# A change to a kernel

A Trainium2 kernel in raw Bass for eight cores. Each change is traced through the code before it is run; then its result is given, and at the end why.

## The inputs

The reference program's inputs, by name, type and shape, before any split over the cores:

~~~text
L0_attn_x: float32 [8, 512, 128]
L0_attn_w_qkv: float32 [384, 128]
L0_attn_w_proj: float32 [128, 128]
L0_attn_b_proj: float32 [128]
L0_ffn_Wr: float32 [128, 8]
L0_ffn_br: float32 [8]
L0_ffn_W1: float32 [8, 128, 128]
L0_ffn_b1: float32 [8, 128]
L0_ffn_W2: float32 [8, 128, 128]
L0_ffn_b2: float32 [8, 128]
L1_attn_Wq: float32 [128, 128]
L1_attn_bq: float32 [128]
L1_attn_Wk: float32 [128, 128]
L1_attn_bk: float32 [128]
L1_attn_Wv: float32 [128, 128]
L1_attn_bv: float32 [128]
L1_attn_Wo: float32 [128, 128]
L1_attn_bo: float32 [128]
L1_ffn_w_gate: float32 [352, 128]
L1_ffn_w_up: float32 [352, 128]
L1_ffn_w_down: float32 [128, 352]
~~~

## The kernel

This version passes the check below. Parts that the changes do not touch are left out, as marked.

~~~python
from contextlib import ExitStack
import concourse.bass as bass
from concourse import mybir
CORES = 8
P = 128
T, D = 512, 128
NT = T // P
H, DH = 16, 8
HG = 4
G = H // HG
E = 8
CAP = CORES * T // E
I = 352
IP = 384
IC = IP // P
BLOCK = 16
U = H * NT
LAG = 26
PVLAG = 2
HALF = T // 2
PAIR = 2
S_RING, RING = 2, 3
P_RING = 4
ROWS = 64
HP = H // 2
QPART = (0, 0, 0, 1, 1, 2)
KPART = (0, 1, 2, 0, 1, 0)
ROW_ORDER = (0, 1, 3, 4, 5, 2)
FIRST_ROW_ORDER = (0, 3, 5, 1, 4, 2)
NEG = len(QPART)
ROW_LOADS = NEG + 1
SQUARE = 32
EPS = 1e-5
BIG = -3.0e38
F32, BF16 = mybir.dt.float32, mybir.dt.bfloat16
I32, U32 = mybir.dt.int32, mybir.dt.uint32
ALU = mybir.AluOpType
ACT = mybir.ActivationFunctionType
X = mybir.AxisListType.X
OWN, LAST = 0, CORES
UNITS = range(CORES + 1)
START = [n * U for n in range(CORES)] + [(CORES + 3) * U]
ATTENTION = [(at + 16 * g, (kind, g)) for g in range(G) for at, kind in (
    (15, "negsplit"), (19, "neg"), (44, "o"), (46, "osum"), (48, "oscale"))] + [(98, ("oback",)), (100, ("proj",))]
PREPARE = [
    (-72, ("load",)), (-60, ("stats", 0)), (-58, ("ln", 0)), (-52, ("xT", 0)), (-48, ("q",)), (-45, ("qsplit",)),
    (-43, ("k",)), (-40, ("ksplit",)), (-24, ("v",)), (-18, ("xb",)),
] + [(-33 + 7 * g, ("rows", g)) for g in range(G)]
ROUTE = [(102, ("stats", 2)), (104, ("ln", 2)), (113, ("xT", 2)), (117, ("logits",)), (119, ("top",)),
         (121, ("argmax",)), (123, ("tally",))]
EXPERTS = [(122, ("gate",)), (124, ("maskT",)), (124, ("xg",)), (128, ("xgT",))]
EXPERTS += [(U * (2 + e // 4) + (6, 26, 43, 57)[e % 4], ("h", e)) for e in range(E)]
YSTEP = (U * 4 + 6, U * 4 + 43, (LAST - 1) * U + 101, (LAST - 1) * U + 101)
EXPERTS += [(YSTEP[t], ("y", t)) for t in range(NT)]
EXPERTS += [(YSTEP[t] + (13 if t > 1 else 1), ("gated", t)) for t in range(NT)]
PREPARE_LAST = [
    (-60, ("count",)), (-59, ("x2",)), (-43, ("stats", 1)), (-42, ("ln", 1)), (-38, ("xT", 1)), (-36, ("k",)),
    (-35, ("q",)), (-34, ("qsplit",)), (-34, ("ksplit",)), (-31, ("v",)), (-30, ("xb",)),
] + [(-33, ("rows", g)) for g in range(G)]
GATED = [
    (107, ("stats", 3)), (108, ("ln", 3)), (109, ("xmax",)), (110, ("fqx",)), (111, ("fmx",)), (120, ("xqT",)),
    (122, ("silu", 0)), (122, ("up", 0)), (123, ("silu", 1)), (123, ("up", 1)), (124, ("hid", 0)), (125, ("hid", 1)),
    (126, ("hmax", 0)), (127, ("silu", 2)), (127, ("up", 2)), (128, ("hscale", 0)), (129, ("silu", 3)),
    (129, ("up", 3)), (130, ("hrec", 0)), (131, ("hid", 2)), (132, ("hlow", 0)), (133, ("fqh", 0)), (134, ("hid", 3)),
    (135, ("hmax", 1)), (136, ("hmagic", 0)), (137, ("fmh", 0)), (138, ("hscale", 1)), (139, ("hrec", 1)),
    (140, ("hlow", 1)), (141, ("fqh", 1)), (142, ("hmagic", 1)), (143, ("fmh", 1)), (144, ("hqT", 0)),
    (145, ("hqT", 1)), (147, ("hqT", 2)), (148, ("hqT", 3)), (149, ("down", 0)), (150, ("down", 1)),
]
WEIGHTS = [(65, ("wscale",)), (67, ("wval",)), (78, ("wmagic",)), (80, ("wround",)), (103, ("wT", 0)), (118, ("wT", 1)),
           (122, ("wT", 2))]
LATER = [(22, ("loads", 0)), (38, ("loads", 1)), (U + 6, ("biases", 0)), (2 * U + 6, ("biases", 1)),
         (3 * U + 6, ("biases", 2)), (4 * U + 6, ("biases", 3)), (5 * U + 6, ("raw",)), (5 * U + 40, ("place",))]
WARM = {
    OWN: [(-57, ("warm", 14, "consts")), (-23, ("warm", 30, "v"))],
    LAST - 1: [(99, ("warm", 5, "turned")), (112, ("warm", 4, "rstd2")), (114, ("warm", 3, "xn2")),
               (118, ("warm", 5, "logits"))],
    LAST: [(-59, ("warm", 7, "count")), (-43, ("warm", 5, "stats1")), (-39, ("warm", 4, "rstd1")),
           (99, ("warm", 5, "turned")), (107, ("warm", 5, "summed")), (108, ("warm", 5, "var3")),
           (108, ("warm", 5, "rstd3")), (111, ("warm", 5, "xrec")), (112, ("warm", 7, "xm")), (121, ("warm", 3, "xq")),
           (130, ("warm", 5, "hamax0")), (133, ("warm", 5, "hrec0")), (135, ("warm", 5, "hamax1")),
           (140, ("warm", 5, "hrec1")), (141, ("warm", 5, "hv1")), (143, ("warm", 5, "hm1"))],
}
def pieces_of(unit):
    if unit == OWN + 1:
        return sorted([(-START[unit] - 32, ("load",))] + ATTENTION + PREPARE[1:] + ROUTE, key=lambda s: s[0])
    return (ATTENTION + (PREPARE_LAST + GATED if unit == LAST else PREPARE + ROUTE)
            + (EXPERTS + LATER if unit == OWN else []) + (WEIGHTS if unit == LAST - 1 else []) + WARM.get(unit, []))
SCHEDULE = sorted(((START[unit] + at, piece, unit) for unit in UNITS for at, piece in pieces_of(unit)),
                  key=lambda s: s[0])
STEPS = range(SCHEDULE[0][0], SCHEDULE[-1][0] + 1)
AT_STEP = {step: [] for step in STEPS}
for _at, _piece, _unit in SCHEDULE:
    AT_STEP[_at].append((_piece, _unit))
FILLING = ("neg", "proj", "xT", "q", "k", "v", "logits", "count", "maskT", "xgT", "h", "y", "xqT",
           "silu", "up", "hqT", "down", "wT")
BANKS = RING + S_RING * PAIR
def tile_at(step, lag):
    for unit in UNITS:
        if 0 <= step - lag - START[unit] < U:
            return unit, step - lag - START[unit]
    return None
def banks():
    of, turn, wide = {}, 0, 0
    for step in STEPS:
        at = tile_at(step, LAG)
        if at and at[1] % PAIR == 0:
            for n in range(PAIR):
                of[("turned", at[1] + n), at[0]] = turn % RING
                turn += 1
        for piece, unit in AT_STEP[step]:
            if piece[0] in FILLING:
                if tile_at(step, 0):
                    of[piece, unit] = turn % RING
                    turn += 1
                elif tile_at(step, LAG):
                    of[piece, unit] = RING + wide % (BANKS - RING)
                    wide += 1
                else:
                    of[piece, unit] = wide % BANKS
                    wide += 1
    return of
BANK = banks()
SOURCE = {("h", 0): ("xgT",), ("y", 0): ("h", E - 1), ("silu", 0): ("xqT",), ("down", 0): ("hqT", 1),
          ("down", 1): ("hqT", NT - 1), ("logits",): ("xT", 2)}
XN_READER, _last = {}, None
for _, _piece, _unit in SCHEDULE:
    if _piece[0] == "ln" and _last:
        XN_READER[_piece, _unit] = _last
    if _piece[0] == "xT":
        _last = _piece, _unit
def layer_of(unit):
    return int(unit == LAST)
def columns_at(step):
    found = []
    for half in range(2):
        at = tile_at(step, LAG + PVLAG + 2 * half)
        if at and at[1] % HG == HG - 1:
            whole = tile_at(step - 2 * half, 0) is not None
            if not (whole and half):
                found.append((at[0], at[1] // HG, slice(HALF * half, T if whole else HALF * (half + 1))))
    return found
def pair_place(unit, u):
    return (unit * U + u) // PAIR % S_RING
def vector_does(step, piece, unit):
    return (tile_at(step, 0) is None and (step > 0 or unit == OWN)
            and (piece, unit) not in ((("ksplit",), LAST), (("fqh", 0), LAST), (("fmh", 0), LAST)))
def scalar_rounds(step, unit):
    return tile_at(step, 0) is None and (step > 0 or unit == OWN)
def ordinals():
    n, of = {}, {}
    def event(kind, *key):
        of[(kind,) + key] = n.get(kind, 0)
        n[kind] = n.get(kind, 0) + 1
    for step in STEPS:
        if at := tile_at(step, 0):
            if at[1] % PAIR == 0:
                event("pair", at[0], at[1] // PAIR)
        if (at := tile_at(step, LAG)) and at[1] % PAIR == 0:
            for u in range(at[1], at[1] + PAIR):
                event(("fill", BANK[("turned", u), at[0]]), ("turned", u), at[0])
        for unit, block, cols in columns_at(step):
            if cols.stop == T:
                event("block", unit, block)
        for piece, unit in AT_STEP[step]:
            if (piece, unit) in BANK:
                event(("fill", BANK[piece, unit]), piece, unit)
            event(("piece", piece), unit)
# ... lines 168 to 172 left out
ORDINAL = ordinals()
def upto(kind, *at):
    return ORDINAL[(kind,) + at] + 1
def times(piece, unit):
    return ORDINAL[("piece", piece), unit] + 1
def fills(piece, unit):
    return ORDINAL[("fill", BANK[piece, unit]), piece, unit] + 1
def two_layers(nc, x, wq0, wk0, wv0, wp0, bp0, wr, br, w1, b1, w2, b2,
               wq1, bq1, wk1, bk1, wv1, bv1, wo1, bo1, wg, wu, wd, earlier, out):
    with ExitStack() as ctx:
        def sb(name, shape, dt=F32):
            return ctx.enter_context(nc.sbuf_tensor(name, shape, dt))
        def sem(name):
            return ctx.enter_context(nc.semaphore(name))
# ... lines 187 to 189 left out
        before = sb("before", [P, P], BF16)
# ... lines 191 to 218 left out
        negmax = sb("negmax", [P, 2, U])
        negrest = sb("negrest", [P, 2, 2, NT])
        negparts = sb("negparts", [P, P], BF16)
        negparts_by_part = negparts[:, 0:HG * 3 * NT].rearrange("p (a h n t) -> p n a h t", a=2, h=2, n=3)
# ... lines 223 to 235 left out
        stats = sb("stats", [P, NT, 6])
# ... lines 237 to 262 left out
        xamax, xscale, xrec = (sb(f"x{n}", [P, NT * D // BLOCK]) for n in ("amax", "scale", "rec"))
# ... lines 264 to 267 left out
        hid, hqT = (hidden[:, at:at + n * w].rearrange("p (n w) -> p n w", n=n)
                    for at, n, w in ((0, NT, I), (NT * I, NT, IP)))
        hamax, hscale, hrec = (sb(f"h{n}", [P, NT, I // BLOCK]) for n in ("amax", "scale", "rec"))
        xv = hidden[:, 0:T].rearrange("p (t d) -> p t d", t=NT)
        xm = hm.rearrange("p n w -> p (n w)")[:, 0:T].rearrange("p (t d) -> p t d", t=NT)
        raw, wval, wmagic = (sb(name, [P, 3, IP])[:] for name in ("raw", "wval", "wmagic"))
        wgrid = wval
        def bank(name, *n):
            return ctx.enter_context(nc.psum_tensor(name, [P, *n, T], F32))
# ... lines 277 to 297 left out
        max_done = sem("max_done")
# ... lines 299 to 306 left out
        negparts_ready = sem("negparts_ready")
        neg_rows = [sem(f"neg_rows{n}") for n in range(HG)]
# ... lines 309 to 337 left out
        SCALE = (float(DH) ** -0.5, float(D) ** -0.5)
        N_FIRST, N_CONSTS = 3, 6
# ... lines 340 to 350 left out
        def rows_in(unit):
            return 16 * (ROW_LOADS * (unit // 2 + 1) - 1)
        def by_group(w, g):
            return w.rearrange("k (d g b a) -> k g a d b", g=G, b=2, a=2)[:, g]
        def norm_of(n, unit):
            return (x0, x2, x1_own if unit == OWN else x1, x3)[n]
        def bcast(m, n):
            return m.unsqueeze(len(m.shape)).to_broadcast(list(m.shape) + [n])
        def blocks(m, d):
            return m.rearrange("p t (b k) -> p t b k", k=BLOCK)
        def wait_copied(engine, piece, unit):
            engine.wait_ge(copied[BANK[piece, unit]], fills(piece, unit))
        def wait_filled(engine, piece, unit):
            engine.wait_ge(filled[BANK[piece, unit]], fills(piece, unit))
        def wait_bank_free(engine, piece, unit):
            if fills(piece, unit) > 1:
                engine.wait_ge(copied[BANK[piece, unit]], fills(piece, unit) - 1)
        def split_in_three(engine, op, part, src, rest, done, first=True):
            if first:
                op.tensor_tensor(part(0), src, one[:].to_broadcast(list(src.shape)), ALU.mult).then_inc(done, 1)
                engine.drain()
            op.tensor_tensor(rest, src, part(0), ALU.subtract)
            second_and_third(engine, op, part, rest, done)
        def second_and_third(engine, op, part, rest, done):
            engine.drain()
            op.tensor_scalar(part(1), rest, 1.0, 0.0, ALU.mult, ALU.add).then_inc(done, 1)
            engine.drain()
            op.tensor_tensor(part(2), rest, part(1), ALU.subtract).then_inc(done, 1)
        def round_to_grid(engine, op, val, magic):
            op.tensor_tensor(val, val, magic, ALU.add)
            engine.drain()
            op.tensor_tensor(val, val, magic, ALU.subtract)
            engine.drain()
        def elementwise(engine, op, step, piece, unit):
# ... lines 385 to 416 left out
            if kind == "xb":
# ... lines 418 to 421 left out
                if unit >= 2:
                    wait_copied(engine, ("proj",), unit - 2)
                layer = layer_of(unit)
                op.tensor_tensor(xb[unit % 2][:], norm_of(layer, unit)[:],
# ... lines 426 to 446 left out
            if kind == "fmh":
# ... lines 448 to 450 left out
                for t in range(ts.start, ts.stop):
                    op.tensor_tensor(blocks(hq[:, t:t + 1, 0:I], I), blocks(hid[:, t:t + 1, :], I),
                                     bcast(hscale[:, t:t + 1, :], BLOCK), ALU.mult).then_inc(hq_ready[piece[1]], 1)
        block = ctx.enter_context(nc.Block())
        @block.sync
        def _(sp):
            for step in STEPS:
                for piece, unit in AT_STEP[step]:
# ... lines 459 to 479 left out
                    if kind == "rows":
# ... lines 481 to 485 left out
                        if unit >= 2 and g == 0:
                            wait_filled(sp, ("turned", U - 1), unit - 2)
                        if at := tile_at(step, 0):
                            sp.wait_ge(max_done, upto("pair", at[0], at[1] // PAIR))
                        of_group = slice(2 * g, 2 * g + 2)
                        source = slice(32 * g, 32 * (g + 1))
                        for n in FIRST_ROW_ORDER if unit == OWN else ROW_ORDER:
                            sp.wait_ge(parts_ready[0], 3 * unit + QPART[n] + 1)
                            sp.wait_ge(parts_ready[1], 3 * unit + KPART[n] + 1)
                            q_and_k = slice(QPART[n], 3 + KPART[n] + 1, 3 + KPART[n] - QPART[n])
                            sp.dma_start(qkx[slot][n::8, of_group, :, :], parts[source, q_and_k, :])\
                              .then_inc(qk_rows[slot][g], 16)
                        if unit >= 2:
                            sp.dma_start(qkx[slot][NEG::8, of_group, 0, :], zeros[source, :])\
                              .then_inc(qk_rows[slot][g], 16)
                    if kind == "neg":
                        g = piece[1]
                        wait_copied(sp, piece, unit)
                        for a in range(2):
                            first = ROWS * a + NEG
                            for h in range(2):
                                at = 3 * NT * (2 * a + h)
                                sp.dma_start(qx[slot][first:first + 8 * 3:8, 2 * g + h, :],
                                             negT[at:at + 3 * NT, :]).then_inc(neg_rows[2 * a + h], 16)
            for a in range(2):
                wait_copied(sp, ("down", a), LAST)
                ts = slice(2 * a, 2 * a + 2)
                sp.dma_start(out.rearrange("(p t) d -> p t d", t=NT)[:, ts, :], y_out[:, ts, :]).then_inc(stored, 16)
            sp.wait_ge(stored, 2 * 16)
        @block.gpsimd
        def _(pool):
            gp = nc.gpsimd
            gp.memset(ident[:], 0.0)
            gp.memset(identb[:], 0.0)
            gp.memset(zeros[:], 0.0).then_inc(consts_ready, 1)
            pool.drain()
            for m in (ident, identb):
                gp.affine_select(out=m[:], in_=m[:], compare_op=ALU.not_equal, fill=1.0, base=0,
                                 pattern=[[-1, P]], channel_multiplier=1).then_inc(consts_ready, 1)
            def other_constants():
                for n in range(2):
                    gp.memset(vx[n][:], 0.0)
                    pool.drain()
                    gp.memset(vx[n][:, :, :, DH:DH + 1], 1.0).then_inc(rows_fixed, 1)
                gp.memset(upto_here[:], 1.0)
                gp.memset(before[:], 1.0)
                gp.memset(onesb[:], 1.0)
                gp.memset(elsewhere[:], 0.0)
                pool.drain()
                gp.affine_select(out=upto_here[:], in_=upto_here[:], compare_op=ALU.is_ge, fill=0.0, base=0,
                                 pattern=[[1, P]], channel_multiplier=-1).then_inc(consts_ready, 1)
                gp.affine_select(out=before[:], in_=before[:], compare_op=ALU.is_gt, fill=0.0, base=0,
                                 pattern=[[1, P]], channel_multiplier=-1).then_inc(consts_ready, 1)
                gp.affine_select(out=elsewhere[:], in_=elsewhere[:], compare_op=ALU.not_equal, fill=BIG, base=0,
                                 pattern=[[1, E], [0, P]], channel_multiplier=-1).then_inc(consts_ready, 1)
                gp.iota(iota8[:], pattern=[[0, NT], [1, E]], base=0, channel_multiplier=0).then_inc(iota_ready, 1)
                gp.memset(b2_sb[:], 0.0)
                gp.memset(chosenT[:], 0.0)
                gp.memset(otherT[:], 0.0)
                gp.memset(raw, 0.0)
                pool.drain()
                gp.memset(wval[:, 0, 0:1], 0.0).then_inc(raw_zeroed, 1)
            for step in STEPS:
                for piece, unit in AT_STEP[step]:
                    kind = piece[0]
                    if kind == "ln":
                        n = piece[1]
                        if (piece, unit) in XN_READER:
                            wait_copied(pool, *XN_READER[piece, unit])
                        pool.wait_ge(var_ready, upto("var", unit, n))
                        gp.tensor_scalar(var_eps[:, n, :], moments[:, n, :, 1], EPS, 0.0, ALU.add, ALU.add)
                        pool.drain()
                        gp.tensor_tensor(rstd[:, n, :], var_eps[:, n, :], power[:], ALU.pow)\
                          .then_inc(rstd_ready[n], 1)
                        if n == 3:
                            gp.memset(hq[:, :, I:IP], 0.0).then_inc(hq_padded, 1)
                        if (piece, unit) == (("ln", 0), 0):
                            other_constants()
                    if kind == "negsplit":
                        g = piece[1]
                        pool.wait_ge(max_done, upto("pair", unit, 8 * g + 7))
                        if upto("neg", unit, g) > 1:
                            for h in range(HG):
                                pool.wait_ge(neg_rows[h], 16 * (upto("neg", unit, g) - 1))
                        neg = negmax[:, unit % 2, 16 * g:16 * (g + 1)].rearrange("p (h t a) -> p a h t", a=2, h=2)
                        split_in_three(pool, gp, lambda n: negparts_by_part[:, n], neg, negrest[:], negparts_ready)
                    if kind == "place":
                        pool.wait_ge(weights_in[1], 16 * len(loads[1]))
                        for j in range(2):
                            for g in range(G):
                                last = gp.tensor_copy(wqk[1][j][:, 32 * g:32 * (g + 1)], by_group(wqk_in[1][j], g))
                        last.then_inc(placed[1], 1)
                    if kind == "wval":
                        pool.wait_ge(w_scaled, 1)
                        gp.tensor_tensor(blocks(wval, IP), blocks(raw, IP), bcast(wrec[:], BLOCK), ALU.mult)\
                          .then_inc(w_valued, 1)
                    if kind == "wround":
                        pool.wait_ge(w_magic, 1)
                        gp.tensor_tensor(wval, wval, wmagic, ALU.add)
                        pool.drain()
# ... lines 586 to 591 left out
        @block.scalar
        def _(act):
            sc = nc.scalar
            act.wait_ge(qkv_weights_in, 16 * len(qkv_loads))
            for j in range(2):
                for g in range(G):
                    last = sc.activation(wqk[0][j][:, 32 * g:32 * (g + 1)], by_group(wqk_in[0][j], g), ACT.Copy)
            last.then_inc(placed[0], 1)
            for step in STEPS:
                at = tile_at(step, LAG)
                if at and at[1] % PAIR == 0:
                    for unit, u in ((at[0], at[1] + n) for n in range(PAIR)):
                        b, hh = u // HG, u % HG
                        bank = BANK[("turned", u), unit]
                        wait_filled(act, ("turned", u), unit)
                        if hh == 0 and upto("block", unit, b) > P_RING:
                            act.wait_ge(block_done, upto("block", unit, b) - P_RING)
                        sc.activation(prob[:, b % P_RING, hh, :], ps_side[bank], ACT.Exp).then_inc(copied[bank], 1)
                for piece, unit in AT_STEP[step]:
                    kind, side = piece[0], BANK.get((piece, unit), 0)
                    ps, ps_copied = ps_side[side], copied[side]
                    if kind == "neg":
                        wait_filled(act, piece, unit)
                        if upto("neg", unit, piece[1]) > 1:
                            for h in range(HG):
                                act.wait_ge(neg_rows[h], 16 * (upto("neg", unit, piece[1]) - 1))
                        sc.activation(negT[:], ps[0:HG * 3 * NT, 0:P // 2].bitcast(BF16), ACT.Copy)\
                          .then_inc(ps_copied, 1)
                    if kind in ("xT", "xgT", "xqT"):
                        dst = xgT if kind == "xgT" else xT
                        wait_filled(act, piece, unit)
                        sc.activation(dst[:], ps[:], ACT.Copy).then_inc(ps_copied, 1)
                    if kind in ("q", "k"):
                        layer, j = layer_of(unit), "qk".index(kind)
                        wait_filled(act, piece, unit)
                        scale = SCALE[layer] if j == 0 else 1.0
                        if layer == 1 and j == 0:
                            act.wait_ge(bias_scaled, 1)
                        bias = 0.0 if layer == 0 else bq1s[:] if j == 0 else bqk1[:, 1:2]
                        if scalar_rounds(step, unit):
# ... lines 632 to 636 left out
                    if kind == "v" and unit != LAST:
                        if unit < 2:
                            act.wait_ge(rows_fixed, unit + 1)
                        wait_filled(act, piece, unit)
                        sc.activation(vx[unit % 2][:, :, :, 0:DH],
                                      ps[:].rearrange("p (t h j) -> p t h j", t=NT, j=DH), ACT.Copy)\
                          .then_inc(ps_copied, 1)
                    if kind == "gate":
                        act.wait_ge(shifted_ready, 1)
                        sc.activation(expl[:], shifted[:], ACT.Exp).then_inc(expl_ready, 1)
                    if kind == "h":
                        e = piece[1]
                        if e == 0:
                            act.wait_ge(weights_in[0], 16 * len(loads[0]))
                        wait_filled(act, piece, unit)
                        sc.activation(hT[:, e, :], ps[:], ACT.Relu, bias=b1_sb[:, e:e + 1]).then_inc(ps_copied, 1)
                    if kind == "maskT":
                        act.wait_ge(raw_zeroed, 1)
                        wait_filled(act, piece, unit)
                        sc.activation(chosenT[0:E, :], ps[0:E, :], ACT.Copy)
                        sc.activation(otherT[0:E, :], ps[0:E, :], ACT.Copy, bias=1.0, scale=-1.0)\
                          .then_inc(ps_copied, 1)
                    if kind == "silu":
                        wait_filled(act, piece, unit)
                        sc.activation(silu2[:, piece[1], :], ps[:, 0:I], ACT.Tanh, scale=0.5).then_inc(tanh_ready, 1)
                    if kind == "hqT":
                        wait_filled(act, piece, unit)
                        sc.activation(hqT[:, piece[1], :], ps[:, 0:IP], ACT.Copy).then_inc(ps_copied, 1)
                    if kind == "wT":
                        n = piece[1]
                        wait_filled(act, piece, unit)
                        dst = wgu_T[:, n, 0:I] if n < 2 else wd_T[:].rearrange("p c k -> p (c k)")
                        sc.activation(dst, ps[:, 0:dst.shape[1]], ACT.Copy).then_inc(ps_copied, 1)
        @block.tensor
        def _(pe):
            te = nc.tensor
            pe.wait_ge(consts_ready, N_FIRST)
            def wait_side_free(step, piece, unit):
                wait_bank_free(pe, piece, unit)
                if BANK[piece, unit] >= RING and unit > OWN:
                    done = upto("pair", unit if unit == LAST and step > START[LAST] else LAST - 1, U // PAIR - 1)
                    pe.wait_ge(max_done, done)
                source = ("xT", layer_of(unit)) if piece[0] in ("q", "k", "v") else SOURCE.get(piece)
                if source and BANK[source, unit] != BANK[piece, unit]:
                    wait_copied(pe, source, unit)
            def turn(ps, ps_filled, src):
                for t in range(NT):
                    last = te.transpose(ps[:, P * t:P * (t + 1)], src(t), ident[:])
                last.then_inc(ps_filled, 1)
            def keep_warm(n):
                for _ in range(n):
                    te.matmul(ps_pv[:], identb[:], zeros[:], start=True, stop=True)
            def event(name, unit):
                return {
                    "consts": (consts_ready, N_FIRST),
                    "turned": (pv_read, upto("o", unit, G - 1)),
                    "v": (qkv_weights_in, 16 * len(qkv_loads)), "xn2": (xn_ready[2], LAST),
                    "rstd1": (rstd_ready[1], 1), "rstd2": (rstd_ready[2], LAST), "rstd3": (rstd_ready[3], 1),
                    "stats1": (stats_ready, upto("var", LAST, 1)), "var3": (var_ready, upto("var", LAST, 3)),
                    "logits": (copied[BANK[("logits",), LAST - 1]], fills(("logits",), LAST - 1)),
                    "count": (copied[BANK[("count",), LAST]], fills(("count",), LAST)),
                    "summed": (copied[BANK[("proj",), LAST]], fills(("proj",), LAST)),
                    "xrec": (xrec_ready, 1), "xm": (xm_ready, 1), "xq": (xq_ready, 1),
                    "hamax0": (hamax_ready, 1), "hamax1": (hamax_ready, 2),
                    "hrec0": (hrec_ready, 1), "hrec1": (hrec_ready, 2), "hv1": (hv_ready, 2), "hm1": (hm_ready, 2),
                }[name]
            for step in STEPS:
                at = tile_at(step, 0)
                if at and at[1] % PAIR == 0:
                    unit, u = at
                    slot, h2, qt, place = unit % 2, u // PAIR // NT, u // PAIR % NT, pair_place(unit, u)
                    if u % (HG * NT) == 0:
                        pe.wait_ge(qk_rows[slot][u // (HG * NT)], rows_in(unit))
                    if u == 0:
                        if unit in (OWN, LAST):
                            for n in range(RING, BANKS):
# ... lines 713 to 715 left out
                                if fill:
                                    pe.wait_ge(copied[n], fill)
                    if upto("pair", unit, u // PAIR) > S_RING:
                        pe.wait_ge(max_done, upto("pair", unit, u // PAIR) - S_RING)
                    scores = [(ps_s[place][:, a, :], qx[slot][ROWS * a:ROWS * (a + 1), h2, P * qt:P * (qt + 1)],
                               kx[slot][ROWS * a:ROWS * (a + 1), h2, :]) for a in range(2)]
                    warm = 2 if unit == OWN and u < LAG else 0
                else:
                    scores, warm = [], 0
                at = tile_at(step, LAG)
                turned = at is not None and at[1] % PAIR == 0
                if turned:
                    unit, u = at
                    slot, g, kt, hh = unit % 2, u // 16, u // HG % NT, u % HG
                    h2 = 2 * g + hh // 2
                    if kt == 0:
                        for a in range(2):
                            pe.wait_ge(neg_rows[2 * a + hh // 2], 16 * upto("neg", unit, g))
                for a in range(2):
                    if turned:
                        bank, rows = BANK[("turned", u + a), unit], slice(ROWS * a, ROWS * (a + 1))
                        wait_bank_free(pe, ("turned", u + a), unit)
                        te.matmul(ps_side[bank], kx[slot][rows, h2, P * kt:P * (kt + 1)], qx[slot][rows, h2, :],
                                  start=True, stop=True).then_inc(filled[bank], 1)
                    if scores:
                        out, q, k = scores[1 - a]
                        last = te.matmul(out, q, k, start=True, stop=True)
                        if a:
                            last.then_inc(scores_ready, 1)
                keep_warm(warm)
                for unit, b, cols in columns_at(step):
                    g, kt = b // NT, b % NT
                    if cols.start == 0:
                        if b == 0:
                            wait_copied(pe, ("v",), unit)
                        if kt == 0 and upto("o", unit, g) > 1:
                            pe.wait_ge(pv_read, upto("o", unit, g) - 1)
                        wait_copied(pe, ("turned", HG * b + HG - 1), unit)
                    for hh in range(HG):
                        last = te.matmul(ps_pv[32 * hh:32 * (hh + 1), cols], vx[unit % 2][:, kt, HG * g + hh, :],
                                         prob[:, b % P_RING, hh, cols], start=(kt == cols.start == 0),
                                         stop=(kt == NT - 1 and cols.stop == T))
                    if cols.stop == T:
                        last.then_inc(block_done, 1)
                for piece, unit in AT_STEP[step]:
                    kind, side, layer = piece[0], BANK.get((piece, unit), 0), layer_of(unit)
                    ps, ps_filled = ps_side[side], filled[side]
                    if kind in FILLING:
                        wait_side_free(step, piece, unit)
                    if kind == "warm":
                        if unit > OWN:
                            wait_copied(pe, ("turned", U - 1), unit if step > START[unit] else unit - 1)
                        pe.wait_ge(*event(piece[2], unit))
                        keep_warm(piece[1])
                    if kind == "neg":
                        pe.wait_ge(negparts_ready, 3 * upto("neg", unit, piece[1]))
                        te.transpose(ps[:, 0:P // 2].bitcast(BF16),
                                     negparts[:], identb[:]).then_inc(ps_filled, 1)
                    if kind == "proj":
                        if unit == 0:
                            pe.wait_ge(weights_in[0], 16 * len(loads[0]))
                        pe.wait_ge(oT_ready, unit + 1)
                        for t in range(NT):
                            last = te.matmul(ps[:, P * t:P * (t + 1)], oT[:, P * t:P * (t + 1)], wo[layer][:],
                                             start=True, stop=True)
                        last.then_inc(ps_filled, 1)
                    if kind == "xT":
                        pe.wait_ge(xn_ready[piece[1]], times(piece, unit))
                        turn(ps, ps_filled, lambda t: xn[:, t, :])
                    if kind in ("q", "k"):
                        if unit in (OWN, LAST):
                            pe.wait_ge(placed[layer], 1)
                        te.matmul(ps[:], wqk[layer]["qk".index(kind)][:], xT[:], start=True, stop=True)\
                          .then_inc(ps_filled, 1)
                    if kind == "v":
                        if unit in (OWN, LAST):
                            pe.wait_ge(*((weights_in[1], 16 * len(loads[1])) if layer else
                                         (qkv_weights_in, 16 * len(qkv_loads))))
                        for t in range(NT):
# ... lines 795 to 802 left out
                    if kind == "count":
                        pe.wait_ge(tally_ready, 1)
                        for t in range(NT):
                            for of in range(NT):
# ... lines 807 to 812 left out
                    if kind == "maskT":
                        pe.wait_ge(mask_ready, 1)
                        pe.wait_ge(consts_ready, N_CONSTS)
                        for t in range(NT):
                            last = te.transpose(ps[0:E, P * t:P * (t + 1)], own_mask[:, t, :], ident[:])
                        last.then_inc(ps_filled, 1)
                    if kind == "xgT":
                        pe.wait_ge(xg_ready, 1)
                        turn(ps, ps_filled, lambda t: xg[:, t, :])
                    if kind == "h":
# ... lines 823 to 833 left out
                    if kind == "xqT":
                        pe.wait_ge(xq_ready, 1)
                        turn(ps, ps_filled, lambda t: xq[:, t, :])
                    if kind in ("silu", "up"):
# ... lines 838 to 840 left out
                    if kind == "hqT":
                        t = piece[1]
                        pe.wait_ge(hq_ready[t // 2], t % 2 + 1)
                        pe.wait_ge(hq_padded, 1)
                        for c in range(IC):
                            last = te.transpose(ps[:, P * c:P * (c + 1)], hq[:, t, P * c:P * (c + 1)], ident[:])
# ... lines 847 to 854 left out
                    if kind == "wT":
                        n = piece[1]
                        pe.wait_ge(w_ready, 1)
                        for c in range(IC):
                            rows = P if n == 2 else min(P, I - P * c)
# ... lines 860 to 863 left out
        def _(dve):
            ve = nc.vector
            def maxima(amax, src):
                return ve.tensor_reduce(amax, src, X, ALU.max, apply_absolute_value=True)
            def scale_of(scale, amax):
                return ve.tensor_scalar(scale, amax, 1.0 / 6.0, 1e-12, ALU.mult, ALU.max)
            def lowered(rec):
                return ve.tensor_scalar(rec, rec, 1.0 - 2.0 ** -24, None, ALU.mult)
            def scales(amax, scale, rec):
                dve.drain()
                scale_of(scale, amax)
                dve.drain()
                ve.reciprocal(rec, scale)
                dve.drain()
                return lowered(rec)
            def magic_of(magic, val):
                ve.tensor_scalar(magic.bitcast(U32), val.bitcast(U32), 0x7F800000, None, ALU.bitwise_and)
                dve.drain()
                return ve.tensor_scalar(magic, magic, 1.0, 1.5 * 2.0 ** 22, ALU.max, ALU.mult)
            def start_rows(slot):
                ve.memset(qx[slot].bitcast(U32), 0)
                ve.memset(kx[slot].bitcast(U32), 0x3F803F80).then_inc(ones_rows, 1)
            ve.memset(power[:], -0.5)
            ve.memset(one[:], 1.0)
            ve.memset(negparts[:], 0.0)
            ve.memset(tally[:], 0.0)
            for step in STEPS:
                at = tile_at(step, 0)
                if at and at[1] % PAIR == PAIR - 1:
                    unit, u = at
                    dve.wait_ge(scores_ready, upto("pair", unit, u // PAIR))
                    ve.tensor_reduce(negmax[:, unit % 2, u + 1 - PAIR:u + 1], ps_s[pair_place(unit, u)][:], X,
                                     ALU.max, negate=True).then_inc(max_done, 1)
# ... lines 897 to 1066 left out
def _by_place(w):
    return w.reshape(H, DH, -1).transpose(1, 0, 2).reshape(D, -1)
def _by_turned(w):
    return w.reshape(G, HG, DH, -1).transpose(1, 0, 2, 3).reshape(D, -1)
def kernel(L0_attn_x, L0_attn_w_qkv, L0_attn_w_proj, L0_attn_b_proj, L0_ffn_Wr, L0_ffn_br, L0_ffn_W1, L0_ffn_b1,
# ... lines 1072 to 1096 left out
    args = {name[3:]: nc.dram_tensor(name, array.shape, mybir.dt.from_np(array.dtype), kind="ExternalInput").ap()
            for name, array in maps[0].items()}
    args["out"] = nc.dram_tensor("out_0", (T, D), F32, kind="ExternalOutput").ap()
# ... lines 1100 to 1103 left out
~~~

## The check

Each version is built for the chip and then run in the instruction-level simulator with its race detector on. The run must end, and the outputs must be finite and agree with the reference within bounds. A version can fail by a data race, a semaphore race, a deadlock, NaN or inf, wrong values, a read of memory that it has not written, or a refusal by the build. The simulator fills memory that was never written with NaN and refuses most reads of bytes that still belong to an earlier tile. The race detector takes semaphore waits and drains, with what follows from them, as order. Queue order serves between TensorE's matmuls and transposes, except in the row-tile case below; on another engine it does not order a compute instruction's write after an earlier compute instruction's read, whatever the distance. It also counts as data races, when nothing orders them, two engines on one PSUM bank and 32-partition quadrant, reads included; two matmuls from different row tiles of one tiling mode into one bank and quadrant; and two Pool instructions in which different Q7 cores both read or both write the same 16 partitions, the cores being counted from each operand's start partition. A wait on an engine's compute instruction covers its earlier compute instructions. Most reads of SBUF or PSUM bytes last written under another tensor's name are refused, padding included.

## Change 1, to the kernel above

~~~diff
--- before.py
+++ after.py
@@ -17,6 +17,7 @@
 U = H * NT
 LAG = 26
 PVLAG = 2
+LAST_LAG, LAST_PVLAG = 16, 8
 HALF = T // 2
 PAIR = 2
 S_RING, RING = 2, 3
@@ -42,6 +43,9 @@
 START = [n * U for n in range(CORES)] + [(CORES + 3) * U]
 ATTENTION = [(at + 16 * g, (kind, g)) for g in range(G) for at, kind in (
     (15, "negsplit"), (19, "neg"), (44, "o"), (46, "osum"), (48, "oscale"))] + [(98, ("oback",)), (100, ("proj",))]
+ATTENTION_LAST = [(at + 8 * q, (kind, q)) for q in range(H // PAIR) for at, kind in ((7, "negsplit"), (11, "neg"))]
+ATTENTION_LAST += [(at + (0, 16, 28, 42)[g], (kind, g)) for g in range(G) for at, kind in (
+    (40, "o"), (42, "osum"), (44, "oscale"))] + [(88, ("oback",)), (90, ("proj",))]
 PREPARE = [
     (-72, ("load",)), (-60, ("stats", 0)), (-58, ("ln", 0)), (-52, ("xT", 0)), (-48, ("q",)), (-45, ("qsplit",)),
     (-43, ("k",)), (-40, ("ksplit",)), (-24, ("v",)), (-18, ("xb",)),
@@ -58,13 +62,13 @@
     (-35, ("q",)), (-34, ("qsplit",)), (-34, ("ksplit",)), (-31, ("v",)), (-30, ("xb",)),
 ] + [(-33, ("rows", g)) for g in range(G)]
 GATED = [
-    (107, ("stats", 3)), (108, ("ln", 3)), (109, ("xmax",)), (110, ("fqx",)), (111, ("fmx",)), (120, ("xqT",)),
-    (122, ("silu", 0)), (122, ("up", 0)), (123, ("silu", 1)), (123, ("up", 1)), (124, ("hid", 0)), (125, ("hid", 1)),
-    (126, ("hmax", 0)), (127, ("silu", 2)), (127, ("up", 2)), (128, ("hscale", 0)), (129, ("silu", 3)),
-    (129, ("up", 3)), (130, ("hrec", 0)), (131, ("hid", 2)), (132, ("hlow", 0)), (133, ("fqh", 0)), (134, ("hid", 3)),
-    (135, ("hmax", 1)), (136, ("hmagic", 0)), (137, ("fmh", 0)), (138, ("hscale", 1)), (139, ("hrec", 1)),
-    (140, ("hlow", 1)), (141, ("fqh", 1)), (142, ("hmagic", 1)), (143, ("fmh", 1)), (144, ("hqT", 0)),
-    (145, ("hqT", 1)), (147, ("hqT", 2)), (148, ("hqT", 3)), (149, ("down", 0)), (150, ("down", 1)),
+    (97, ("stats", 3)), (98, ("ln", 3)), (99, ("xmax",)), (100, ("fqx",)), (101, ("fmx",)), (110, ("xqT",)),
+    (112, ("silu", 0)), (112, ("up", 0)), (113, ("silu", 1)), (113, ("up", 1)), (114, ("hid", 0)), (115, ("hid", 1)),
+    (116, ("hmax", 0)), (117, ("silu", 2)), (117, ("up", 2)), (118, ("hscale", 0)), (119, ("silu", 3)),
+    (119, ("up", 3)), (120, ("hrec", 0)), (121, ("hid", 2)), (122, ("hlow", 0)), (123, ("fqh", 0)), (124, ("hid", 3)),
+    (125, ("hmax", 1)), (126, ("hmagic", 0)), (127, ("fmh", 0)), (128, ("hscale", 1)), (129, ("hrec", 1)),
+    (130, ("hlow", 1)), (131, ("fqh", 1)), (132, ("hmagic", 1)), (133, ("fmh", 1)), (134, ("hqT", 0)),
+    (135, ("hqT", 1)), (137, ("hqT", 2)), (138, ("hqT", 3)), (139, ("down", 0)), (140, ("down", 1)),
 ]
 WEIGHTS = [(65, ("wscale",)), (67, ("wval",)), (78, ("wmagic",)), (80, ("wround",)), (103, ("wT", 0)), (118, ("wT", 1)),
            (122, ("wT", 2))]
@@ -75,15 +79,15 @@
     LAST - 1: [(99, ("warm", 5, "turned")), (112, ("warm", 4, "rstd2")), (114, ("warm", 3, "xn2")),
                (118, ("warm", 5, "logits"))],
     LAST: [(-59, ("warm", 7, "count")), (-43, ("warm", 5, "stats1")), (-39, ("warm", 4, "rstd1")),
-           (99, ("warm", 5, "turned")), (107, ("warm", 5, "summed")), (108, ("warm", 5, "var3")),
-           (108, ("warm", 5, "rstd3")), (111, ("warm", 5, "xrec")), (112, ("warm", 7, "xm")), (121, ("warm", 3, "xq")),
-           (130, ("warm", 5, "hamax0")), (133, ("warm", 5, "hrec0")), (135, ("warm", 5, "hamax1")),
-           (140, ("warm", 5, "hrec1")), (141, ("warm", 5, "hv1")), (143, ("warm", 5, "hm1"))],
+           (89, ("warm", 5, "turned")), (97, ("warm", 5, "summed")), (98, ("warm", 5, "var3")),
+           (98, ("warm", 5, "rstd3")), (101, ("warm", 5, "xrec")), (102, ("warm", 7, "xm")), (111, ("warm", 3, "xq")),
+           (120, ("warm", 5, "hamax0")), (123, ("warm", 5, "hrec0")), (125, ("warm", 5, "hamax1")),
+           (130, ("warm", 5, "hrec1")), (131, ("warm", 5, "hv1")), (133, ("warm", 5, "hm1"))],
 }
 def pieces_of(unit):
     if unit == OWN + 1:
         return sorted([(-START[unit] - 32, ("load",))] + ATTENTION + PREPARE[1:] + ROUTE, key=lambda s: s[0])
-    return (ATTENTION + (PREPARE_LAST + GATED if unit == LAST else PREPARE + ROUTE)
+    return ((ATTENTION_LAST if unit == LAST else ATTENTION) + (PREPARE_LAST + GATED if unit == LAST else PREPARE + ROUTE)
             + (EXPERTS + LATER if unit == OWN else []) + (WEIGHTS if unit == LAST - 1 else []) + WARM.get(unit, []))
 SCHEDULE = sorted(((START[unit] + at, piece, unit) for unit in UNITS for at, piece in pieces_of(unit)),
                   key=lambda s: s[0])
@@ -99,10 +103,33 @@
         if 0 <= step - lag - START[unit] < U:
             return unit, step - lag - START[unit]
     return None
+def turned_at(step):
+    for unit in UNITS:
+        u = step - (LAST_LAG if unit == LAST else LAG) - START[unit]
+        if 0 <= u < U:
+            return unit, u
+    return None
+def turned_tile(unit, u):
+    g, kt, h, a = (u // 16, u // 2 % 4, u // 8 % 2, u % 2) if unit == LAST else (u // 16, u // 4 % 4, u // 2 % 2, u % 2)
+    return NT * g + kt, 2 * h + a
+def last_of(unit, b):
+    return 16 * (b // NT) + 9 + 2 * (b % NT) if unit == LAST else HG * b + HG - 1
+def summed_at(step):
+    for unit in UNITS:
+        for b in range(U // HG):
+            at = START[unit] + HG * b + HG - 1 + LAG + PVLAG
+            if unit == LAST:
+                at = START[unit] + LAST_LAG + (HG * b + HG - 1 + LAST_PVLAG if b < U // HG // 2 else
+                                               last_of(unit, b) + PVLAG)
+            if step == at:
+                return unit, b
+    return None
+def neg_count(unit, n, h):
+    return unit * G + (n // 2 + int(n % 2 >= h) if unit == LAST else n + 1)
 def banks():
     of, turn, wide = {}, 0, 0
     for step in STEPS:
-        at = tile_at(step, LAG)
+        at = turned_at(step)
         if at and at[1] % PAIR == 0:
             for n in range(PAIR):
                 of[("turned", at[1] + n), at[0]] = turn % RING
@@ -112,7 +139,7 @@
                 if tile_at(step, 0):
                     of[piece, unit] = turn % RING
                     turn += 1
-                elif tile_at(step, LAG):
+                elif turned_at(step):
                     of[piece, unit] = RING + wide % (BANKS - RING)
                     wide += 1
                 else:
@@ -133,11 +160,11 @@
 def columns_at(step):
     found = []
     for half in range(2):
-        at = tile_at(step, LAG + PVLAG + 2 * half)
-        if at and at[1] % HG == HG - 1:
+        at = summed_at(step - 2 * half)
+        if at:
             whole = tile_at(step - 2 * half, 0) is not None
             if not (whole and half):
-                found.append((at[0], at[1] // HG, slice(HALF * half, T if whole else HALF * (half + 1))))
+                found.append((at[0], at[1], slice(HALF * half, T if whole else HALF * (half + 1))))
     return found
 def pair_place(unit, u):
     return (unit * U + u) // PAIR % S_RING
@@ -155,7 +182,7 @@
         if at := tile_at(step, 0):
             if at[1] % PAIR == 0:
                 event("pair", at[0], at[1] // PAIR)
-        if (at := tile_at(step, LAG)) and at[1] % PAIR == 0:
+        if (at := turned_at(step)) and at[1] % PAIR == 0:
             for u in range(at[1], at[1] + PAIR):
                 event(("fill", BANK[("turned", u), at[0]]), ("turned", u), at[0])
         for unit, block, cols in columns_at(step):
@@ -365,6 +392,12 @@
         def wait_bank_free(engine, piece, unit):
             if fills(piece, unit) > 1:
                 engine.wait_ge(copied[BANK[piece, unit]], fills(piece, unit) - 1)
+        def wait_sent(engine, unit, n):
+            if upto("neg", unit, n) > 1:
+                before = (unit, n - 1) if n else (unit - 1, G - 1)
+                for h in range(HG):
+                    if neg_count(*before, h % 2):
+                        engine.wait_ge(neg_rows[h], 16 * neg_count(*before, h % 2))
         def split_in_three(engine, op, part, src, rest, done, first=True):
             if first:
                 op.tensor_tensor(part(0), src, one[:].to_broadcast(list(src.shape)), ALU.mult).then_inc(done, 1)
@@ -499,11 +532,11 @@
                             sp.dma_start(qkx[slot][NEG::8, of_group, 0, :], zeros[source, :])\
                               .then_inc(qk_rows[slot][g], 16)
                     if kind == "neg":
-                        g = piece[1]
+                        g, hs = (piece[1] // 2, [piece[1] % 2]) if unit == LAST else (piece[1], range(2))
                         wait_copied(sp, piece, unit)
                         for a in range(2):
                             first = ROWS * a + NEG
-                            for h in range(2):
+                            for h in hs:
                                 at = 3 * NT * (2 * a + h)
                                 sp.dma_start(qx[slot][first:first + 8 * 3:8, 2 * g + h, :],
                                              negT[at:at + 3 * NT, :]).then_inc(neg_rows[2 * a + h], 16)
@@ -562,13 +595,14 @@
                         if (piece, unit) == (("ln", 0), 0):
                             other_constants()
                     if kind == "negsplit":
-                        g = piece[1]
-                        pool.wait_ge(max_done, upto("pair", unit, 8 * g + 7))
-                        if upto("neg", unit, g) > 1:
-                            for h in range(HG):
-                                pool.wait_ge(neg_rows[h], 16 * (upto("neg", unit, g) - 1))
-                        neg = negmax[:, unit % 2, 16 * g:16 * (g + 1)].rearrange("p (h t a) -> p a h t", a=2, h=2)
-                        split_in_three(pool, gp, lambda n: negparts_by_part[:, n], neg, negrest[:], negparts_ready)
+                        of = 8 if unit == LAST else 16
+                        first, last = of * piece[1], of * (piece[1] + 1)
+                        pool.wait_ge(max_done, upto("pair", unit, last // PAIR - 1))
+                        wait_sent(pool, unit, piece[1])
+                        hs = slice(first // 8 % 2, first // 8 % 2 + of // 8)
+                        neg = negmax[:, unit % 2, first:last].rearrange("p (h t a) -> p a h t", a=2, t=NT)
+                        split_in_three(pool, gp, lambda n: negparts_by_part[:, n, :, hs], neg, negrest[:, :, hs],
+                                       negparts_ready)
                     if kind == "place":
                         pool.wait_ge(weights_in[1], 16 * len(loads[1]))
                         for j in range(2):
@@ -598,10 +632,10 @@
                     last = sc.activation(wqk[0][j][:, 32 * g:32 * (g + 1)], by_group(wqk_in[0][j], g), ACT.Copy)
             last.then_inc(placed[0], 1)
             for step in STEPS:
-                at = tile_at(step, LAG)
+                at = turned_at(step)
                 if at and at[1] % PAIR == 0:
                     for unit, u in ((at[0], at[1] + n) for n in range(PAIR)):
-                        b, hh = u // HG, u % HG
+                        b, hh = turned_tile(unit, u)
                         bank = BANK[("turned", u), unit]
                         wait_filled(act, ("turned", u), unit)
                         if hh == 0 and upto("block", unit, b) > P_RING:
@@ -612,9 +646,7 @@
                     ps, ps_copied = ps_side[side], copied[side]
                     if kind == "neg":
                         wait_filled(act, piece, unit)
-                        if upto("neg", unit, piece[1]) > 1:
-                            for h in range(HG):
-                                act.wait_ge(neg_rows[h], 16 * (upto("neg", unit, piece[1]) - 1))
+                        wait_sent(act, unit, piece[1])
                         sc.activation(negT[:], ps[0:HG * 3 * NT, 0:P // 2].bitcast(BF16), ACT.Copy)\
                           .then_inc(ps_copied, 1)
                     if kind in ("xT", "xgT", "xqT"):
@@ -722,15 +754,17 @@
                     warm = 2 if unit == OWN and u < LAG else 0
                 else:
                     scores, warm = [], 0
-                at = tile_at(step, LAG)
+                at = turned_at(step)
                 turned = at is not None and at[1] % PAIR == 0
                 if turned:
                     unit, u = at
-                    slot, g, kt, hh = unit % 2, u // 16, u // HG % NT, u % HG
+                    b, hh = turned_tile(unit, u)
+                    slot, g, kt = unit % 2, b // NT, b % NT
                     h2 = 2 * g + hh // 2
                     if kt == 0:
                         for a in range(2):
-                            pe.wait_ge(neg_rows[2 * a + hh // 2], 16 * upto("neg", unit, g))
+                            pe.wait_ge(neg_rows[2 * a + hh // 2],
+                                       16 * neg_count(unit, h2 if unit == LAST else g, hh // 2))
                 for a in range(2):
                     if turned:
                         bank, rows = BANK[("turned", u + a), unit], slice(ROWS * a, ROWS * (a + 1))
@@ -750,7 +784,7 @@
                             wait_copied(pe, ("v",), unit)
                         if kt == 0 and upto("o", unit, g) > 1:
                             pe.wait_ge(pv_read, upto("o", unit, g) - 1)
-                        wait_copied(pe, ("turned", HG * b + HG - 1), unit)
+                        wait_copied(pe, ("turned", last_of(unit, b)), unit)
                     for hh in range(HG):
                         last = te.matmul(ps_pv[32 * hh:32 * (hh + 1), cols], vx[unit % 2][:, kt, HG * g + hh, :],
                                          prob[:, b % P_RING, hh, cols], start=(kt == cols.start == 0),
~~~

### Trace

1. The diff, in order.
   - `LAST_LAG, LAST_PVLAG = 16, 8`: new lags.
   - `ATTENTION_LAST`: eight `negsplit`/`neg` pieces at 7+8q and 11+8q; `o` at 40, 56, 68, 82; `osum` 2 later, `oscale` 4 later; `oback` 88, `proj` 90.
   - `GATED` and its `WARM[LAST]` entries: 10 steps earlier. `pieces_of` selects the new list.
   - `turned_at`, `turned_tile`, `last_of`, `summed_at`, `neg_count`: new helpers.
   - `banks`, `columns_at`, `ordinals`: use the helpers (PSUM banks, `filled`/`copied` counts).
   - `wait_sent`: replaces the `neg_rows` waits on Pool and ScalarE.
   - SP `neg`: one h per piece in LAST. Pool `negsplit`: 8 or 16 columns, halves of `negparts`, `negrest`.
   - ScalarE exp, TensorE turned matmuls and the PV wait: new tile order.

2. Units other than LAST. `turned_tile` gives NT*(u//16)+u//4%4 = u//4 and 2*(u//2%2)+u%2 = u%4, the old values. `last_of` gives 4b+3. `summed_at` gives START+4b+3+28, the old step. `neg_count` gives 4*unit+n+1, which equals the old ordinal. In `negsplit`, 16g//8%2 = 0, so `hs` is 0:2, the whole. Nothing moves there.

3. Does a local name spoil the tensor `before`? `wait_sent` assigns `before` inside its own function, so the SBUF tensor in the outer scope stays bound. No effect.

4. Shapes in `negsplit` for LAST. q=0: columns 0:8, `hs` 0:1. q=1: 8:16, `hs` 1:2. q=7: 56:64, `hs` 1:2. The rearrange with a=2, t=4 leaves h=1, giving [P,2,1,4]. `negparts_by_part[:, n, :, hs]` and `negrest[:, :, hs]` have the same shape. Scores use h2 = u//2//NT = u//8, so the eight columns are exactly head pair q. The shapes and contents agree.

5. Which rows are sent? `negparts` is laid out (a h n t), so rows 12*(2a+h) onward belong to (a,h). SP reads `negT[at:at+12]` with `at = 12*(2a+h)`, only for h = q%2, into `qx[..., 2*(q//2)+h, :]`. The other half of the transpose is older data, initialised by `ve.memset(negparts[:], 0.0)` or later splits, and is not sent.

6. Semaphore values. Units 0 to 7 give each `neg_rows` 32 completions. `neg_count(8,0,0)` = 33, `(8,0,1)` = 32, `(8,1,0)` = `(8,1,1)` = 33, `(8,2,0)` = 34, `(8,2,1)` = 33, `(8,7,·)` = 36. These match the DMAs: q even raises h=0, q odd raises h=1. For q=0 `before` is (7,3), value 32.
   Can two DMAs on one semaphore be in flight together? DMA q=2 follows ScalarE's copy q=2, which waited `wait_sent(act, 8, 2)`, h=0 at 33*16. So DMA q=0 has its full count first. The Trainium skill's DMA page says only the full increment means all data landed; each wait here asks for full multiples. No mixed counts.

7. Overwrites. Pool's `part(0)` of q writes `negparts` after DMA q-1 has landed, hence after copy and transpose q-1. `negT` is rewritten under the same wait. `negrest` is rewritten after the drain behind `part(0)`, which covers the previous readers. Scores must not see the neg rows: DMA q writes h2=q only after `max_done` for pair 4q+3, and later scores read other h2. Ordered.

8. TensorE turned matmuls. u=0 at step 16 needs neg 0, issued at step 11; u=8 at 24 needs neg 1 at 19; u=56 at 72 needs neg 7 at 67. The wait is `neg_count(8, h2, h)` with h2=2g+h, that is 33+g, for both a; `kt == 0` occurs exactly at u%8 = 0, at each change of h2. Right.

9. `prob` with P_RING 4. In LAST, group g fills blocks 4g..4g+3 with hh 0,1, then hh 2,3. Block b ends at u = 16g+9+2kt, as `last_of` says. hh==0 comes first for each block and waits for block b-4; later hh follow on ScalarE. PV waits on `last_of(b)`, whose exp covers the earlier ones.
   PV steps: 27, 31, 35, 39, 43, 47, 51, 55, then 59, 61, 63, 65, then 75, 77, 79, 81. Last exps: b=0 step 24, b=4 40, b=7 46, b=11 62, b=12 72, b=15 78. All precede.

10. Is there a cycle? b=7, u=22 is exp'd at step 38 and waits for block 3, whose PV is at step 39, a later step. TensorE at 38 needs ring banks from turns three earlier, and at 39 waits for u=15, exp'd at 30. It reaches PV 3 without the blocked exp. The same holds for b=11: exp step 54, PV 7 at 55. Group 3: b=12 at 64 waits for PV 59; b=15 at 70 waits for block 11, finished at 67. No cycle.

11. Halves of PV. Steps 59, 61, 63 are inside the score span, so whole; b=11 at 65 and 67. At 65 the half-1 search finds b=10, skipped because it was whole. At 77: b=13 columns 0:256, then b=12 columns 256:512. `start` is set only for b=12, columns 0:256, at step 75. It clears the bank's bits, so 256:512 is first overwritten by b=12 at 77 and added to by b=13 at 79. `block_done` order is 12, 13, 14, 15 at 77, 79, 81, 83. Sums stay right.
    `o` for g=0..2 at 40, 56, 68 follows 39, 55, 67. For g=3 it stands at 82 before 83, just as 92 stood before 93; TensorE does not need it to reach 83. New groups start at 43, 59, 75 behind `pv_read`.

12. Banks. Negs 0 to 6 lie inside the score span and take ring banks; neg 7 at 67 takes a wide bank, as the old neg 3 did, and waits for every `max_done`. Thus the tail's wide numbering is unchanged. Turned fills end at 79; `proj` at 90 and later use `wait_bank_free`. Both row tiles of a pair have different ring banks. Fill counts come from the same `turned_at` order that the engines walk.

13. Tail. Every piece from `oback` on moves by 10, like the last PV and last turned step, so relative order holds. `oscale` of g=1 moves from 64 to 60, inside the score span; its code is in the lines left out. Its g=0 copy, formerly at 48 in LAST, was already inside the span, so either placement already occurred in this unit.

14. Weighing. No fault appears in counts, banks, rows or order. The riskiest new access is ScalarE's exp into a `prob` slot reused while four blocks are half filled; `act.wait_ge(block_done, upto("block", unit, b) - P_RING)` at hh==0 closes it, and step 10 shows that it makes no cycle. The residual risk lies in the unprinted elementwise code. The forecast is a pass.

Verdict before the run: it passes the check (chance of passing: 84 in 100).

### Result

The version passed the check. It also gave the right result on a Trainium2 chip.

## Why change 1 passed

A near version deadlocked:

~~~text
DeadlockException: Deadlock detected!
simulate(): machine quiescent with 40 timeline(s) still parked — deadlock:
  core 0 I-1008: parked on SemWait { wait: SyncWait { sync_type: semaphore, id: 144, ant_name: Some("copied5"), wait_mode: sem_ge_imm, wait_value: Some(6), wait_reg: None }, receive_overhead_ns: 0 }
  core 0 I-1912: parked on SemWait { wait: SyncWait { sync_type: semaphore, id: 146, ant_name: Some("var_ready"), wait_mode: sem_ge_imm, wait_value: Some(18), wait_reg: None }, receive_overhead_ns: 35 }
[cut]
~~~

From that version to this one:

~~~diff
--- before.py
+++ after.py
@@ -45,5 +45,5 @@
     (15, "negsplit"), (19, "neg"), (44, "o"), (46, "osum"), (48, "oscale"))] + [(98, ("oback",)), (100, ("proj",))]
 ATTENTION_LAST = [(at + 8 * q, (kind, q)) for q in range(H // PAIR) for at, kind in ((7, "negsplit"), (11, "neg"))]
-ATTENTION_LAST += [(at + (16 * g if g < G - 1 else 42), (kind, g)) for g in range(G) for at, kind in (
+ATTENTION_LAST += [(at + (0, 16, 28, 42)[g], (kind, g)) for g in range(G) for at, kind in (
     (40, "o"), (42, "osum"), (44, "oscale"))] + [(88, ("oback",)), (90, ("proj",))]
 PREPARE = [
@@ -120,5 +120,5 @@
             at = START[unit] + HG * b + HG - 1 + LAG + PVLAG
             if unit == LAST:
-                at = START[unit] + LAST_LAG + (HG * b + HG - 1 + LAST_PVLAG if b < U // HG - NT else
+                at = START[unit] + LAST_LAG + (HG * b + HG - 1 + LAST_PVLAG if b < U // HG // 2 else
                                                last_of(unit, b) + PVLAG)
             if step == at:
~~~

The tight place is reuse of the four `prob` slots. ScalarE waits at `hh == 0` for `block_done` of block b-4, while TensorE refills only three ring banks. In LAST a block's exp starts well before its last one, so the PV step of block b-4 must precede the turned matmul that needs the blocked bank.

`summed_at` fixes this. With `b < U // HG // 2`, block 11 uses `last_of(unit, b) + PVLAG`: 16 + 47 + 2 = 65, second half at 67. The exp of u=54, which opens block 15 at step 70, finds it done.

The near version had `b < U // HG - NT`, so block 11 was summed at 16 + 47 + 8 = 71. The scores have ended by then, so its second half and `block_done` fall at 73. At step 72 TensorE fills u=57 in the bank of u=54 and waits for that exp. The exp waits for block 11, whose PV stands behind that wait in TensorE's own queue. This rule comes from the code.

The message names neither party of the cycle. Its `copied5` and `var_ready` waits are likely SP at `down` and Pool at `("ln", 3)`, both stuck downstream; the rest is cut. In both versions the earlier blocks keep a margin of one step: u=38 waits at 54 for block 7 at 55, before the refill at 56.

The trace in hindsight. The forecast was right. Step 10 decided it: it set `prob` waits of blocks 7, 11, 12 and 15 against the PV step and found block 11 "finished at 67" before u=54 at step 70, exactly the line that the near version breaks. Steps 9 and 11 gave the right PV steps and halves.

Step 12 has one false count: "Turned fills end at 79". Fills are made only at even u, so the last pair, u=62 and 63, is filled at step 78. The conclusion stands, since `proj` comes at 90.

Step 13 rested on left-out `oscale` code, and step 14 left doubt about the unprinted `elementwise` lines. The pass settles that doubt for this version in the simulator and for its result on the chip.

To carry over. When a kernel's tile order changes so that blocks fill interleaved, set each slot-reuse wait against the step that completes the old block, split halves included. Then check that the same queue does not first need a bank held by the blocked reader.
